# A change to a kernel

A Trainium2 kernel in raw Bass. Each change is traced through the code before it is run; then its result is given, and at the end why.

## The inputs

From the reference program:

~~~python
kernel_name = 'mk_macaron_d1_jaxref_r8_813a41'
~~~

The reference program's inputs, by name, type and shape:

~~~text
L0_attn_x: float32 [16, 512, 128]
L0_attn_Wq: float32 [128, 128]
L0_attn_bq: float32 [128]
L0_attn_Wk: float32 [128, 128]
L0_attn_bk: float32 [128]
L0_attn_Wv: float32 [128, 128]
L0_attn_bv: float32 [128]
L0_attn_Wo: float32 [128, 128]
L0_attn_bo: float32 [128]
L0_attn_head_mask: float32 [16]
L0_ffn_gate_w: float32 [8, 128]
L0_ffn_w_gate: float32 [8, 128, 176]
L0_ffn_w_up: float32 [8, 128, 176]
L0_ffn_w_down: float32 [8, 176, 128]
L0_ffn_sw_gate: float32 [128, 352]
L0_ffn_sw_up: float32 [128, 352]
L0_ffn_sw_down: float32 [352, 128]
~~~

## The kernel

This version passes the check below. Parts that the changes do not touch are left out, as marked.

~~~python
import concourse.bass as bass
from concourse import mybir
from contextlib import ExitStack
F32 = mybir.dt.float32
F32R = mybir.dt.float32r
BF16 = mybir.dt.bfloat16
ALU = mybir.AluOpType
ACT = mybir.ActivationFunctionType
AX = mybir.AxisListType
P = 128
D = 128
E, F, FS = 8, 176, 352
ROUTED, HID = E * F, E * F + FS
TILES = -(-HID // P)
RTILES = ROUTED // P
S = 512
NT = S // P
# ... lines 18 to 24 left out
PRODUCTS = ((0, 0), (0, 1), (1, 0))
# ... lines 26 to 30 left out
X_USES = ("m1", "o3", "norm", "out", "m2", "o0", "v", "x", "m3", "o1", "q", "k", "m0", "o2")
EPS = 1e-5
TOPK_EPS = 1e-20
SCALE = 2.5
# ... lines 35 to 45 left out
    def half(self, per, more=0):
        const = (self.k // 2) * per + more
        return const if isinstance(self.j, int) else self.j * per + const
    def step(self, n):
        return Turn(self.j, self.k + n)
    def of(self, dram):
        return dram[self.k] if isinstance(self.j, int) else dram[self.j * 2 + self.k]
def need(eng, sem, value):
    if isinstance(value, int) and value <= 0:
        return
    eng.wait_ge(sem, value)
# ... lines 57 to 67 left out
def setup(nc, dram, w, feed):
    with ExitStack() as ctx:
# ... lines 70 to 72 left out
        down = sb("down_full", [P, TILES, D])
        wq, wk = sb("wq_full", [P, D]), sb("wk_full", [P, D])
        wo, mask_rows = sb("wo_full", [P, D]), sb("mask_rows", [P, 1])
        selector = sb("selector_full", [PARTS * E, P])
# ... lines 77 to 82 left out
        bank = ctx.enter_context(nc.psum_tensor("p_setup", [P, S], F32))
        begin, second = Turn(0, 0), Turn(0, 1)
# ... lines 85 to 95 left out
        def _(sp):
            feed.load_in(sp, begin)
            feed.load_in(sp, second)
            sp.dma_start(w.gate_w[:], dram["gate_w_t"]).then_inc(gate_w_loaded, 16)
            sp.dma_start(w.rank[:], dram["rank"]).then_inc(rank_loaded, 16)
# ... lines 101 to 111 left out
            for dst, name in ((w.bv, "bv"), (w.bo, "bo")):
                sp.dma_start(dst[:], dram[name].rearrange("(a n) -> a n", a=1)
                             .to_broadcast([P, dram[name].shape[0]])).then_inc(attn_loaded, 16)
            sp.wait_ge(attn_loaded, 16 * 7)
        @block.tensor
        def _(pe):
            pe.wait_ge(ident_loaded, 16)
            feed.prep_transpose(pe, bank, begin)
            feed.prep_transpose(pe, bank, second)
            pe.wait_ge(gate_w_loaded, 16)
            feed.prep_logits(pe, bank, begin)
        @block.scalar
        def _(act):
# ... lines 125 to 135 left out
            feed.norm_apply(act, second)
            for n, (loaded, value, full, high, _) in enumerate(splits):
                act.wait_ge(loaded, value)
                nc.scalar.activation(high, full, ACT.Copy).then_inc(high_done, 1)
                if n == 0:
                    feed.xt_copy(act, bank, begin)
                    feed.xt_copy(act, bank, second)
# ... lines 143 to 157 left out
        def _(dve):
# ... lines 159 to 161 left out
            feed.norm_stats(dve, second)
            for part in range(3):
                feed.norm_var(dve, begin, part)
            for n, (_, _, full, high, low) in enumerate(splits):
                dve.wait_ge(high_done, n + 1)
                nc.vector.tensor_tensor(low, full, high.bitcast(F32), ALU.subtract).then_inc(low_done, 1)
                if n == 0:
# ... lines 169 to 172 left out
                    nc.vector.tensor_copy(w.selector[0:PARTS * E, :], selector[:])
                if n == 1:
                    dve.wait_ge(rank_loaded, 16)
                    for part in range(feed.EARLY_PARTS):
                        feed.route(dve, bank, begin, part)
            dve.wait_ge(attn_loaded, 16 * 7)
            nc.vector.tensor_scalar(w.wo[:], wo[:], mask_rows[:], None, ALU.mult)
            dve.wait_ge(low_done, len(splits))
class NormBuffers:
    def __init__(self, sb):
        self.stats = sb("stats", [P, NT, 6])
        self.mean_sum, self.mean_diff, self.m2 = sb("mean_sum", [P, NT]), sb("mean_diff", [P, NT]), sb("m2", [P, NT])
        self.mean, self.diff2, self.var_within = sb("mean", [P, NT]), sb("diff2", [P, NT]), sb("var_within", [P, NT])
        self.var_eps, self.rstd = sb("var_eps", [P, NT]), sb("rstd", [P, NT])
def normalisation(nc, dve, x_in, xn, n, x_in_loaded, stats_done, var_ready, rstd_ready, normed, xn_turned):
    V = nc.vector
    STEPS = 3
    def norm_stats(b):
# ... lines 191 to 193 left out
        last.then_inc(stats_done, 1)
    def norm_var(b):
        even_mean, even_m2, odd_mean, odd_m2 = (n.stats[:, :, i] for i in (1, 2, 4, 5))
        dve.wait_ge(stats_done, b.count(STEPS, 1))
        V.tensor_tensor(n.mean_sum[:], even_mean, odd_mean, ALU.add)
        V.tensor_tensor(n.mean_diff[:], even_mean, odd_mean, ALU.subtract)
        V.tensor_tensor(n.m2[:], even_m2, odd_m2, ALU.add).then_inc(stats_done, 1)
        dve.wait_ge(stats_done, b.count(STEPS, 2))
        V.tensor_scalar(n.mean[:], n.mean_sum[:], 0.5, None, ALU.mult)
        V.scalar_tensor_tensor(n.diff2[:], n.mean_diff[:], 0.25, n.mean_diff[:], ALU.mult, ALU.mult)
        V.tensor_scalar(n.var_within[:], n.m2[:], 1.0 / D, EPS, ALU.mult, ALU.add).then_inc(stats_done, 1)
        dve.wait_ge(stats_done, b.count(STEPS, 3))
        need(dve, rstd_ready, b.count(1))
        V.tensor_tensor(n.var_eps[:], n.diff2[:], n.var_within[:], ALU.add).then_inc(var_ready, 1)
    def norm_apply(b):
        dve.wait_ge(rstd_ready, b.count(1, 1))
        need(dve, xn_turned, b.count(1))
        for t in range(NT):
            last = V.tensor_scalar(xn[:, t, :], x_in[b.par][:, t, :], n.mean[:, t:t + 1],
                                   n.rstd[:, t:t + 1], ALU.subtract, ALU.mult)
        last.then_inc(normed, 1)
    return norm_stats, norm_var, norm_apply
def statistics(nc, dve, x_in, n, x_in_loaded, stats_done, var_ready, applied, steps_applied):
    V = nc.vector
    STEPS = 3
    def norm_stats(b):
# ... lines 220 to 222 left out
        last.then_inc(stats_done, 1)
    def norm_var(b):
        even_mean, even_m2, odd_mean, odd_m2 = (n.stats[:, :, i] for i in (1, 2, 4, 5))
        dve.wait_ge(stats_done, b.count(STEPS, 1))
        V.tensor_tensor(n.mean_sum[:], even_mean, odd_mean, ALU.add)
        V.tensor_tensor(n.mean_diff[:], even_mean, odd_mean, ALU.subtract)
        V.tensor_tensor(n.m2[:], even_m2, odd_m2, ALU.add).then_inc(stats_done, 1)
        dve.wait_ge(stats_done, b.count(STEPS, 2))
        need(dve, applied, b.count(steps_applied))
        V.tensor_scalar(n.mean[:], n.mean_sum[:], 0.5, None, ALU.mult)
        V.scalar_tensor_tensor(n.diff2[:], n.mean_diff[:], 0.25, n.mean_diff[:], ALU.mult, ALU.mult)
        V.tensor_scalar(n.var_within[:], n.m2[:], 1.0 / D, EPS, ALU.mult, ALU.add).then_inc(stats_done, 1)
        dve.wait_ge(stats_done, b.count(STEPS, 3))
        V.tensor_tensor(n.var_eps[:], n.diff2[:], n.var_within[:], ALU.add).then_inc(var_ready, 1)
    return norm_stats, norm_var
class AttentionFront:
    NORM_STEPS = 3
    PACK_DMA = (2 * len(PRODUCTS) + MAX_PARTS) * 16
    def __init__(self, nc, ctx, w, src):
# ... lines 242 to 245 left out
        self.x_in = pair(sb, "x_in", [P, NT, D])
        self.centred, self.xn = sb("centred", [P, NT, D]), sb("xn", [P, NT, D])
# ... lines 248 to 253 left out
        self.stats_done, self.var_ready, self.norm_step = sem("stats_done"), sem("var_ready"), sem("norm_step")
# ... lines 255 to 262 left out
    def pack_block(self, sp, b, o, c):
        part = PRODUCTS[c][o == "k"]
        sp.wait_ge((self.high_ready, self.low_ready)[part][o], b.count(1, 1))
        sp.dma_start(self.w.pack[o][b.par][c:P:STEP, :, :].bitcast(F32), (self.high, self.low)[part][o][:].bitcast(F32))\
            .then_inc(self.packed[b.par], 16)
    def clear_max_rows(self, sp, b):
        for m in range(MAX_PARTS):
            sp.dma_start(self.w.pack["q"][b.par][max_row(m):P:ROWS, :, :].bitcast(F32),
                         self.w.zero_rows[:].unsqueeze(1).to_broadcast([QUAD, NQ, S])).then_inc(self.packed[b.par], 16)
    def turn_x(self, pe, bank, b, n):
        need(pe, self.x_bank_drained, n)
        pe.wait_ge(self.norm_step, b.count(self.NORM_STEPS, self.NORM_STEPS))
        for t in range(NT):
            last = self.nc.tensor.transpose(bank[:, t * P:(t + 1) * P], self.xn[:, t, :], self.w.ident[:])
        last.then_inc(self.x_bank_filled, 1)
    def project_qk(self, pe, bank, b, weights, n):
# ... lines 279 to 281 left out
        matmul(bank[:], weights[0][:], self.xt_high[:], start=True, stop=False)
        matmul(bank[:], weights[1][:], self.xt_high[:], start=False, stop=False)
        matmul(bank[:], weights[0][:], self.xt_low[:], start=False, stop=True).then_inc(self.x_bank_filled, 1)
    def project_v(self, pe, bank, n):
        pe.wait_ge(self.x_bank_drained, n)
        for t in range(NT):
            last = self.nc.tensor.matmul(bank[:, t * P:(t + 1) * P], self.xt[:, t * P:(t + 1) * P], self.w.wv[:],
                                         start=True, stop=True)
        last.then_inc(self.x_bank_filled, 1)
    def x_copy(self, act, bank, b, n):
        act.wait_ge(self.x_bank_filled, n + 1)
        need(act, self.xt_low_ready, b.count(1))
        self.nc.scalar.activation(self.xt[:], bank[:], ACT.Copy).then_inc(self.x_bank_drained, 1)
# ... lines 295 to 297 left out
    def operand(self, act, bank, b, o, bias, n):
        act.wait_ge(self.x_bank_filled, n + 1)
        need(act, self.low_ready[o], b.count(1))
        self.nc.scalar.activation(self.full[o][:], bank[:], ACT.Identity, bias=bias[:])\
# ... lines 302 to 307 left out
    def centre(self, pool, b):
        per_row = self.norm.mean[:].unsqueeze(2).to_broadcast([P, NT, D])
        pool.wait_ge(self.var_ready, b.count(1, 1))
        self.nc.gpsimd.tensor_tensor(self.centred[:], self.x_in[b.par][:], per_row, ALU.subtract)\
            .then_inc(self.norm_step, 1)
    def root(self, pool, b):
        pool.wait_ge(self.var_ready, b.count(1, 1))
        self.nc.gpsimd.tensor_tensor(self.norm.rstd[:], self.norm.var_eps[:], self.w.minus_half[:, 0:NT], ALU.pow)\
            .then_inc(self.norm_step, 1)
    def scale(self, pool, b, turned):
        per_row = self.norm.rstd[:].unsqueeze(2).to_broadcast([P, NT, D])
        pool.wait_ge(self.norm_step, b.count(self.NORM_STEPS, 2))
        need(pool, self.x_bank_filled, turned)
        self.nc.gpsimd.tensor_tensor(self.xn[:], self.centred[:], per_row, ALU.mult).then_inc(self.norm_step, 1)
    def x_rest(self, pool, b):
        pool.wait_ge(self.xt_high_ready, b.count(1, 1))
        self.nc.gpsimd.tensor_tensor(self.xt_low[:], self.xt[:], self.xt_high[:].bitcast(F32),
                                     ALU.subtract).then_inc(self.xt_low_ready, 1)
    def operand_low(self, pool, b, o):
        pool.wait_ge(self.high_ready[o], b.count(1, 1))
        self.nc.gpsimd.tensor_tensor(self.low[o][:], self.full[o][:], self.high[o][:].bitcast(F32), ALU.subtract)\
            .then_inc(self.low_ready[o], 1)
    def values(self, dve, bank, b, n):
        w = self.w
        dve.wait_ge(self.x_bank_filled, n + 1)
        self.nc.vector.tensor_tensor(w.values[b.par][:, :, :, 0:HD],
                                     bank[:].rearrange("p (t h d) -> p t h d", t=NT, d=HD),
                                     w.bv[:].rearrange("p (h d) -> p h d", d=HD).unsqueeze(1)
                                     .to_broadcast([P, NT, HEADS, HD]), ALU.add).then_inc(self.x_bank_drained, 1)
class FeedBuffers:
    def __init__(self, nc, ctx):
# ... lines 339 to 341 left out
        self.x_in = pair(sb, "x_in", [P, NT, D])
        self.xn = pair(sb, "xn", [P, NT, D])
# ... lines 344 to 346 left out
        self.moment = {n: sb(n, [P, NT2]) for n in
                       ("mean_sum", "mean_diff", "m2", "mean", "diff2", "var_within", "var_eps", "rstd", "shift")}
        self.small = {n: sb(n, [P, NT2, E]) for n in
                      ("z", "tanh", "first_ranks", "first", "z2", "is_second", "second_ranks", "second",
                       "chosen", "denominator", "exps", "inverse", "scores", "picked", "combine", "rest")}
        self.one = {n: sb(n, [P, NT2]) for n in
                    ("top", "first_rank", "top2", "second_rank", "total", "total_inv", "sum2", "sum2_eps", "sum2_inv")}
        self.combine_parts = sb("combine_parts", [P, NT2, PARTS * E], BF16)
class Feed:
    ROUTE_PARTS = (2, 2, 2, 2, 3, 2, 2, 2, 2, 2, 2, 3)
    ROUTE_STEPS = sum(ROUTE_PARTS)
    EARLY_PARTS = 5
    STATS_STEPS = 4
    def __init__(self, nc, ctx, name, w, buffers, src):
        self.nc, self.w = nc, w
        sem = lambda n: ctx.enter_context(nc.semaphore(f"{name}_{n}"))
        pair = lambda make, n, *a: [make(f"{n}{i}", *a) for i in range(2)]
        self.x_in, self.xn, self.xt = buffers.x_in, buffers.xn, buffers.xt
        self.xt_high, self.xt_low, self.stats = buffers.xt_high, buffers.xt_low, buffers.stats
        self.moment, self.small, self.one = buffers.moment, buffers.small, buffers.one
        self.combine_parts = buffers.combine_parts
        self.x_in_loaded = pair(sem, "x_in_loaded")
        self.stats_done, self.var_ready, self.rstd_ready = sem("stats_done"), sem("var_ready"), sem("rstd_ready")
        self.shift_ready = sem("shift_ready")
        self.normed, self.xn_turned, self.xt_copied = sem("normed"), sem("xn_turned"), sem("xt_copied")
        self.xt_high_ready, self.xt_low_ready = sem("xt_high_ready"), sem("xt_low_ready")
        self.logits_ready, self.z_ready, self.tanh_ready = sem("logits_ready"), sem("z_ready"), sem("tanh_ready")
# ... lines 374 to 379 stand in the diff
    def prep_transpose(self, pe, bank, b):
        pe.wait_ge(self.normed, b.count(1, 1))
        if b.par == 0:
            need(pe, self.combine_copied, b.half(1))
        else:
            pe.wait_ge(self.xt_copied, b.count(1))
        for t in range(NT):
            last = self.nc.tensor.transpose(bank[:, t * P:(t + 1) * P], self.xn[b.par][:, t, :], self.w.ident[:])
        last.then_inc(self.xn_turned, 1)
    def prep_logits(self, pe, bank, b):
        pe.wait_ge(self.xt_copied, b.count(1, 2))
        for t in range(2 * NT):
            half, cols = t // NT, slice(t % NT * P, (t % NT + 1) * P)
            last = self.nc.tensor.matmul(bank[:, t * E:(t + 1) * E], self.xt[half][:, cols],
                                    self.w.gate_w[:], start=True, stop=True)
        last.then_inc(self.logits_ready, 1)
    def norm_apply(self, act, b):
        act.wait_ge(self.shift_ready, b.half(1, 1))
        need(act, self.xn_turned, b.count(1, -1))
        for t in range(NT):
            at = b.par * NT + t
            last = self.nc.scalar.activation(self.xn[b.par][:, t, :], self.x_in[b.par][:, t, :], ACT.Identity,
                                        bias=self.moment["shift"][:, at:at + 1], scale=self.moment["rstd"][:, at:at + 1])
        last.then_inc(self.normed, 1)
    def xt_copy(self, act, bank, b):
        act.wait_ge(self.xn_turned, b.count(1, 1))
        need(act, self.logits_ready, b.half(1))
        need(act, self.xt_low_ready, b.count(1, -1))
        self.nc.scalar.activation(self.xt[b.par][:], bank[:], ACT.Copy).then_inc(self.xt_copied, 1)
    def xt_split(self, act, b):
        act.wait_ge(self.xt_copied, b.count(1, 1))
        self.nc.scalar.activation(self.xt_high[b.par][:], self.xt[b.par][:], ACT.Copy).then_inc(self.xt_high_ready, 1)
    def tanh(self, act, b):
        act.wait_ge(self.z_ready, b.half(1, 1))
        self.nc.scalar.activation(self.small["tanh"][:], self.small["z"][:], ACT.Tanh, scale=0.5).then_inc(self.tanh_ready, 1)
    def rstd_duo(self, pool, b):
        pool.wait_ge(self.var_ready, b.half(1, 1))
        need(pool, self.normed, b.count(1))
        self.nc.gpsimd.tensor_tensor(self.moment["rstd"][:], self.moment["var_eps"][:], self.w.minus_half[:],
                                ALU.pow).then_inc(self.rstd_ready, 1)
    def xt_rest(self, pool, b):
        pool.wait_ge(self.xt_high_ready, b.count(1, 1))
        self.nc.gpsimd.tensor_tensor(self.xt_low[b.par][:], self.xt[b.par][:], self.xt_high[b.par][:].bitcast(F32),
                                ALU.subtract).then_inc(self.xt_low_ready, 1)
    def norm_stats(self, dve, b):
        V = self.nc.vector
        dve.wait_ge(self.x_in_loaded[b.par], b.half(16, 16))
# ... lines 427 to 514 stand in the diff
    PART_RING = 7
    NT2 = 2 * NT
    with ExitStack() as ctx:
        sb = lambda n, shape, dt=F32: ctx.enter_context(nc.sbuf_tensor(f"{name}_{n}", shape, dt))
        pb = lambda n, shape=(P, S): ctx.enter_context(nc.psum_tensor(f"{name}_{n}", list(shape), F32))
        sem = lambda n: ctx.enter_context(nc.semaphore(f"{name}_{n}"))
        pair = lambda make, n, *a: [make(f"{n}{i}", *a) for i in range(2)]
        x_res = pair(sb, "x_res", [P, NT, D])
        x_out = pair(sb, "x_out", [P, NT, D])
        combine_t = sb("combine_t", [P, 2, S], BF16)
        silu = pair(sb, "silu", [P, S])
        gated = pair(sb, "gated", [P, S])
        hidden = [sb(f"hidden{i}", [P, S]) for i in range(RING)]
        hid_high = [sb(f"hid_high{i}", [P, S], F32R) for i in range(PART_RING)]
        hid_low = [sb(f"hid_low{i}", [P, S], F32R) for i in range(PART_RING)]
        yt = sb("yt", [P, S])
        p_gate, p_up = pair(pb, "p_gate"), pair(pb, "p_up")
        p_spread = pb("p_spread")
        p_y = pair(pb, "p_y")
        p_prep = pb("p_prep")
        x_res_loaded, stored = pair(sem, "x_res_loaded"), pair(sem, "stored")
        zeroed = sem("zeroed")
        gate_ready, up_ready, spread_ready = sem("gate_ready"), sem("up_ready"), sem("spread_ready")
        silu_ready, gated_ready, weighted_ready = sem("silu_ready"), sem("gated_ready"), sem("weighted_ready")
        high_ready, low_ready, down_done = sem("high_ready"), sem("low_ready"), sem("down_done")
        y_copied, y_turned, out_ready = sem("y_copied"), sem("y_turned"), sem("out_ready")
        xt_high, xt_low = feed.xt_high, feed.xt_low
        xt_low_ready, combine_turned, combine_copied = feed.xt_low_ready, feed.combine_turned, feed.combine_copied
# ... lines 543 to 549 left out
        part = lambda turn, f: (turn.par * TILES + f) % PART_RING
# ... lines 551 to 553 left out
        def _(sp):
            def batch(b, first, last):
# ... lines 556 to 569 left out
                if not first:
# ... lines 571 to 579 left out
        def _(pe):
# ... lines 581 to 584 left out
            def prep_combine(b):
                pe.wait_ge(feed.route_step, b.half(feed.ROUTE_STEPS, feed.ROUTE_STEPS))
                out = p_prep[:].bitcast(BF16)
                for t in range(NT2):
                    last = nc.tensor.transpose(out[0:PARTS * E, t * P:(t + 1) * P],
# ... lines 590 to 599 left out
            def spread(b):
                need(pe, weighted_ready, b.count(RTILES))
                pe.wait_ge(combine_copied, b.half(1, 1))
                nc.tensor.matmul(p_spread[:], w.selector[:], combine_t[:, b.par, :],
                                 start=True, stop=True).then_inc(spread_ready, 1)
            def down(b, f):
                n, s = width(f), part(b, f)
# ... lines 607 to 616 left out
            def batch(b, first, last):
                pe.wait_ge(xt_low_ready, b.count(1, 1))
                for f in range(TILES):
# ... lines 620 to 622 left out
                    elif not first:
                        down(b.step(-1), TILES + f - LAG)
                    if f == (1 if first else 0):
                        if first:
                            prep_combine(b)
                        spread(b)
                    if f == 6 and not first:
                        final_transpose(b.step(-1))
                    if followed(b) and b.par == 0:
                        if f == 8:
                            feed.prep_transpose(pe, p_prep, b.step(2))
                        if f == 10:
                            feed.prep_transpose(pe, p_prep, b.step(3))
                        if f == 12:
                            feed.prep_logits(pe, p_prep, b.step(2))
# ... lines 638 to 641 left out
            def front_piece(at):
                c, d = following
                if at == 10:
                    pe.wait_ge(combine_copied, NB // 2)
                    front.turn_x(pe, p_prep, c, 0)
                if at == 15:
                    front.project_qk(pe, p_prep, c, w.wq, 1)
                if at == 17:
                    front.project_qk(pe, p_prep, c, w.wk, 2)
                if at == 18:
                    front.project_v(pe, p_prep, 3)
                if at == 20:
                    front.turn_x(pe, p_prep, d, 4)
                if at == 25:
                    front.project_qk(pe, p_prep, d, w.wq, 5)
                if at == 26:
                    front.project_qk(pe, p_prep, d, w.wk, 6)
# ... lines 659 to 665 left out
        def _(act):
            def combine_copy(b):
                act.wait_ge(combine_turned, b.half(1, 1))
                need(act, spread_ready, b.count(1))
                nc.scalar.activation(combine_t[0:PARTS * E, :, :].rearrange("p b s -> p (b s)"),
                                     p_prep[:].bitcast(BF16)[0:PARTS * E, :], ACT.Copy).then_inc(combine_copied, 1)
# ... lines 672 to 676 left out
            def high_tile(b, f):
# ... lines 678 to 682 left out
                need(act, down_done, b.count(TILES, f + 1 - PART_RING))
                nc.scalar.activation(hid_high[part(b, f)][0:n, :], hidden[s][0:n, :], ACT.Copy).then_inc(high_ready, 1)
            def y_copy(b):
                act.wait_ge(down_done, b.count(TILES, TILES))
                need(act, y_turned, b.count(1))
                nc.scalar.activation(yt[:], p_y[b.par][:], ACT.Copy).then_inc(y_copied, 1)
            def batch(b, first, last):
                for f in range(TILES):
                    silu_tile(b, f)
                    if first and f == 1:
                        combine_copy(b)
                    if f > 0:
                        high_tile(b, f - 1)
                    elif not first:
                        high_tile(b.step(-1), TILES - 1)
                    if f == 5 and not first:
                        y_copy(b.step(-1))
                    if f == 4 and not last:
                        need(act, up_ready, b.step(1).count(TILES, -TILES))
                        feed.xt_split(act, b.step(1))
                    if followed(b) and b.par == 0:
                        if f == 6:
                            feed.norm_apply(act, b.step(2))
                        if f == 7:
                            feed.norm_apply(act, b.step(3))
                        if f == 9:
                            feed.xt_copy(act, p_prep, b.step(2))
                        if f == 11:
                            feed.xt_copy(act, p_prep, b.step(3))
                    if followed(b) and b.par == 1:
                        if f == 1:
                            feed.tanh(act, b.step(1))
                        if f == 13:
                            combine_copy(b.step(1))
                    front_piece(front_slot(b, f))
            def front_piece(at):
                c, d = following
                if at == 11:
                    front.x_copy(act, p_prep, c, 0)
                if at == 12:
                    front.x_split(act, 0)
                if at == 16:
                    front.operand(act, p_prep, c, "q", w.bq, 1)
                if at == 17:
                    front.operand_high(act, c, "q", 1)
                if at == 18:
                    front.operand(act, p_prep, c, "k", w.bk, 2)
                if at == 19:
                    front.operand_high(act, c, "k", 2)
                if at == 21:
                    front.x_copy(act, p_prep, d, 4)
                if at == 22:
                    front.x_split(act, 4)
                if at == 25:
                    front.operand(act, p_prep, d, "q", w.bq, 5)
                if at == 26:
                    front.operand_high(act, d, "q", 5)
                if at == 27:
                    front.operand(act, p_prep, d, "k", w.bk, 6)
            feed.tanh(act, Turn(0, 0))
            all_batches(act, batch)
            high_tile(Turn(0, NB - 1), TILES - 1)
            if front:
# ... lines 746 to 748 left out
        def _(pool):
            def low_tile(b, f):
                n, s, r = width(f), slot(b, f), part(b, f)
                pool.wait_ge(high_ready, b.count(TILES, f + 1))
                nc.gpsimd.tensor_tensor(hid_low[r][0:n, :], hidden[s][0:n, :],
                                        hid_high[r][0:n, :].bitcast(F32), ALU.subtract).then_inc(low_ready, 1)
            def batch(b, first, last):
                for f in range(TILES):
                    if f > 0:
                        low_tile(b, f - 1)
                    elif not first:
# ... lines 760 to 765 left out
            def front_piece(at):
# ... lines 767 to 771 left out
                if at == 8:
                    front.scale(pool, c, 0)
# ... lines 774 to 779 left out
                if at == 16:
                    front.scale(pool, d, 1)
# ... lines 782 to 795 left out
        def _(dve):
            V = nc.vector
            def gated_tile(b, f):
                n, s = width(f), slot(b, f)
                dve.wait_ge(silu_ready, b.count(TILES, f + 1))
                dve.wait_ge(up_ready, b.count(TILES, f + 1))
                if f < RTILES:
                    out = gated[f % 2]
                else:
                    need(dve, low_ready, b.count(TILES, f + 1 - RING))
                    out = hidden[s]
                V.tensor_tensor(out[0:n, :], silu[f % 2][0:n, :], p_up[f % 2][0:n, :], ALU.mult).then_inc(gated_ready, 1)
            def weighted_tile(b, f):
                dve.wait_ge(gated_ready, b.count(TILES, f + 1))
                dve.wait_ge(spread_ready, b.count(1, 1))
                need(dve, low_ready, b.count(TILES, f + 1 - RING))
                V.tensor_tensor(hidden[slot(b, f)][:], gated[f % 2][:], p_spread[:], ALU.mult).then_inc(weighted_ready, 1)
            def residual(b):
                dve.wait_ge(y_turned, b.count(1, 1))
                dve.wait_ge(x_res_loaded[b.par], b.half(16, 16))
                need(dve, stored[b.par], b.half(16))
                V.scalar_tensor_tensor(x_out[b.par][:], p_y[b.par][:].rearrange("p (t d) -> p t d", d=D), 0.5,
                                       x_res[b.par][:], ALU.mult, ALU.add).then_inc(out_ready, 1)
            def batch(b, first, last):
                for f in range(TILES):
                    if 0 < f <= RTILES:
                        weighted_tile(b, f - 1)
                    gated_tile(b, f)
                    if f == 7 and not first:
                        residual(b.step(-1))
                    if followed(b) and b.par == 0:
# ... lines 827 to 840 stand in the diff
                if at == 2:
                    front_stats(c)
                if at == 3:
                    front_var(c)
                if at == 11:
                    front_stats(d)
                if at == 13:
                    front_var(d)
                if at == 19:
                    front.values(dve, p_prep, c, 3)
            if front:
                front_stats, front_var = statistics(nc, dve, front.x_in, front.norm, front.x_in_loaded,
                                                    front.stats_done, front.var_ready, front.norm_step,
                                                    front.NORM_STEPS)
            for part in range(feed.EARLY_PARTS, len(feed.ROUTE_PARTS)):
                feed.route(dve, p_prep, Turn(0, 0), part)
            all_batches(dve, batch)
            residual(Turn(0, NB - 1))
def attention(nc, w, front, feed, src, dst):
    UNITS = NQ * NT
    AHEAD = 8
    PAIRS = 2 * UNITS
    RING = 4 * QUAD
    MAX_DMA = MAX_PARTS * 16
    MAX_SPLIT = MAX_PARTS
    inv_sqrt = 1.0 / HD ** 0.5
    with ExitStack() as ctx:
        sb = lambda n, shape, dt=F32: ctx.enter_context(nc.sbuf_tensor(f"attn_{n}", shape, dt))
        pb = lambda n, shape=(P, S): ctx.enter_context(nc.psum_tensor(f"attn_{n}", list(shape), F32))
        sem = lambda n: ctx.enter_context(nc.semaphore(f"attn_{n}"))
        pair = lambda make, n, *a: [make(f"{n}{i}", *a) for i in range(2)]
        x_res = pair(sb, "x_res", [P, NT, D])
        x_bias = sb("x_bias", [P, NT, D])
        x_out = pair(sb, "x_out", [P, NT, D])
# ... lines 875 to 878 left out
        exps = [sb(f"exps{i}", [P, 2, S]) for i in range(RING // 2)]
        o_raw = pair(sb, "o_raw", [P, S])
        sums_inv = sb("sums_inv", [P, NT, QUAD])
        o_norm = sb("o_norm", [P, NT, D])
# ... lines 883 to 951 left out
        def _(pe):
# ... lines 953 to 975 left out
            def times_values(b, u):
# ... lines 977 to 984 left out
                for h in range(QUAD):
                    last = nc.tensor.matmul(p_o[h * COLS:(h + 1) * COLS, :],
                                            values[b.par][:, t, g * QUAD + h, :],
                                            exps[(2 * u + h // 2) % len(exps)][:, h % 2, :], start=t == 0, stop=t == NT - 1,
# ... lines 989 to 1033 left out
            def pieces(b, u, is_first, is_last):
# ... lines 1035 to 1044 left out
                if u == 5:
                    turn_max(b, 2, uses(b, "m2"))
# ... lines 1047 to 1064 left out
                if u == 14:
                    if is_last:
                        pe.wait_ge(feed.z_ready, 1)
# ... lines 1068 to 1090 left out
        def _(act):
# ... lines 1092 to 1096 left out
            def exponential(b, n):
                act.wait_ge(exp_tile, b.count(PAIRS, n + 1))
                need(act, pv_done, b.count(UNITS, (n - len(exps)) // 2 + 1))
                nc.scalar.activation(exps[n % len(exps)][:], score_bank("exp", b, n)[:], ACT.Exp, scale=inv_sqrt)\
# ... lines 1101 to 1126 left out
            def pieces(b, u, half, is_first):
# ... lines 1128 to 1137 left out
                if now == (5, 1):
                    copy_max(b, 2, uses(b, "m2"))
# ... lines 1140 to 1165 left out
        def _(pool):
            G = nc.gpsimd
            def split_max(b, g, turned):
# ... lines 1169 to 1171 left out
                G.tensor_tensor(out[:, 0, :, :], neg_max[g % 2][:], w.zeros[:], ALU.add).then_inc(max_split, 1)
                pool.wait_ge(max_split, b.count(MAX_SPLIT * NQ, MAX_SPLIT * g + 1))
                G.tensor_tensor(out[:, 1, :, :], neg_max[g % 2][:], out[:, 0, :, :].bitcast(F32), ALU.subtract)\
# ... lines 1175 to 1181 left out
            def add_bias(b, drained):
                pool.wait_ge(x_res_loaded[b.par], b.half(16, 16))
                need(pool, x_bank_drained, drained)
                G.tensor_tensor(x_bias[:], x_res[b.par][:], w.bo[:].unsqueeze(1).to_broadcast([P, NT, D]),
                                ALU.add).then_inc(bias_ready, 1)
            def batch(b, is_first, is_last):
# ... lines 1188 to 1192 left out
                if there(e):
                    front.centre(pool, e)
                    front.root(pool, e)
                    front.scale(pool, e, 5 if is_first else uses(a, "x") + 1)
                split_max(b, 2, uses(a, "m0") + 1 if not is_first else FIRST_USES.index("m0") + 1)
                add_bias(b, 0 if is_first else uses(b, "out") + 1)
                pack_max(b, 2, uses(b, "m2") + 1)
# ... lines 1200 to 1205 left out
                if there(c):
                    split_max(c, 0, uses(b, "m2") + 1)
# ... lines 1208 to 1218 left out
        def _(dve):
            V = nc.vector
            norm_stats, norm_var = statistics(nc, dve, front.x_in, front.norm, front.x_in_loaded,
                                              front.stats_done, front.var_ready, front.norm_step,
                                              front.NORM_STEPS)
            def take_max(b, u, half):
# ... lines 1225 to 1230 left out
                V.tensor_reduce(neg_max[g % 2][:, j:j + 2, t], score_bank("max", b, n)[:], AX.X, ALU.max,
# ... lines 1232 to 1235 left out
            def normalise(b, g, n):
                quads = p_x[:].rearrange("p (t h c) -> p t h c", t=NT, c=COLS)
                dve.wait_ge(x_bank_filled, n + 1)
                V.reciprocal(sums_inv[:], quads[:, :, :, HD]).then_inc(sums_inverted, 1)
                dve.wait_ge(sums_inverted, b.count(NQ, g + 1))
                out = o_norm[:, :, g * QUAD * HD:(g + 1) * QUAD * HD].rearrange("p t (h d) -> p t h d", d=HD)
                V.tensor_tensor(out, quads[:, :, :, 0:HD], sums_inv[:].unsqueeze(3)
                                .to_broadcast([P, NT, QUAD, HD]), ALU.mult).then_inc(x_bank_drained, 1)
            def residual(b, n):
# ... lines 1245 to 1247 left out
                V.tensor_tensor(x_out[b.par][:], p_x[:].rearrange("p (t d) -> p t d", d=D), x_bias[:],
                                ALU.add).then_inc(x_bank_drained, 1)
# ... lines 1250 to 1259 left out
            def feed_pieces(now):
# ... lines 1261 to 1265 left out
                if now in steps:
                    feed.norm_var(dve, following[0], steps[now])
                part = 2 * (now[0] - 12) + now[1]
                if 0 <= part < feed.EARLY_PARTS:
                    feed.route(dve, p_x, following[0], part)
            def pieces(b, now, is_first):
                a, c, e = b.step(-1), b.step(1), b.step(2)
                if there(e):
                    if now == (2, 0):
                        norm_stats(e)
                    if now == (3, 0):
                        norm_var(e)
# ... lines 1278 to 1297 left out
class Weights:
    def __init__(self, nc, ctx):
        sb = lambda name, shape, dt=F32: ctx.enter_context(nc.sbuf_tensor(name, shape, dt))
        both = lambda name, shape: [sb(f"{name}_high", shape, F32R), sb(f"{name}_low", shape, F32R)]
        self.gate, self.up = both("gate", [P, HID]), both("up", [P, HID])
        self.down = both("down", [P, TILES, D])
        self.wq, self.wk = both("wq", [P, D]), both("wk", [P, D])
        self.wv, self.wo = sb("wv", [P, D]), sb("wo", [P, D])
        self.bq, self.bk, self.bv, self.bo = sb("bq", [P, 1]), sb("bk", [P, 1]), sb("bv", [P, D]), sb("bo", [P, D])
        self.gate_w = sb("gate_w", [P, E])
        self.rank = sb("rank", [P, NT, E])
# ... lines 1309 to 1315 left out
def program(nc, dram, out):
    after_ffn = nc.dram_tensor("after_ffn", [NB * S, D], F32, kind="Internal").ap()
    after_attn = nc.dram_tensor("after_attn", [NB * S, D], F32, kind="Internal").ap()
# ... lines 1319 to 1324 left out
        feed = Feed(nc, ctx, "ffn1", w, buffers, x)
# ... lines 1326 to 1330 left out
def kernel(**inputs):
# ... lines 1332 to 1343 left out
    arrays["rank"] = np.ascontiguousarray(np.broadcast_to(np.arange(E, 0, -1, dtype=np.float32), (P, NT, E)))
    tile_units = P // E
    units = lambda a: a.reshape(E, -1, RTILES, tile_units, a.shape[-1])
    by_tile = lambda a: units(a.transpose(0, 2, 1)[:, None]).transpose(4, 2, 0, 3, 1).reshape(D, ROUTED)
    arrays |= {"w_gate": by_tile(data["w_gate"]), "w_up": by_tile(data["w_up"]),
               "w_down": data["w_down"].reshape(E, RTILES, tile_units, D).transpose(0, 2, 1, 3).reshape(P, RTILES, D)}
    expert = np.arange(P) // tile_units
    arrays["selector"] = (np.arange(PARTS * E)[:, None] % E == expert[None, :]).astype(np.float32)
# ... lines 1352 to 1355 left out
    out = nc.dram_tensor("out", (NB, S, D), F32, kind="ExternalOutput").ap()
# ... lines 1357 to 1359 left out
~~~

## The check

Each version is built for the chip and then run in the instruction-level simulator with its race detector on. The run must end, and the outputs must be finite and agree with the reference within bounds. A version can fail by a data race, a semaphore race, a deadlock, NaN or inf, wrong values, a read of memory that it has not written, or a refusal by the build. The simulator fills memory that was never written with NaN and refuses most reads of bytes that still belong to an earlier tile.

## Change 1, to the kernel above

~~~diff
--- before.py
+++ after.py
@@ -374,6 +374,20 @@
         self.route_step = sem("route_step")
         self.combine_turned, self.combine_copied = sem("combine_turned"), sem("combine_copied")
         self.src_b = src.rearrange("(b p t) d -> b p t d", p=P, t=NT)
+    WIDE_IN_BANK = {"z": 1, "z2": 2, "is_second": 3, "second": 4, "chosen": 5, "denominator": 6, "inverse": 3,
+                    "combine": 2, "rest": 1}
+    NARROW_IN_BANK = {"first_rank": 0, "second_rank": 1, "total_inv": 2, "sum2": 3, "sum2_inv": 4,
+                      "mean_sum": 5, "m2": 6, "mean": 7, "var_within": 0}
+    def wide(self, name, bank):
+        if bank is None or name not in self.WIDE_IN_BANK:
+            return self.small[name][:]
+        at = self.WIDE_IN_BANK[name] * 2 * NT * E
+        return bank[:, at:at + 2 * NT * E].rearrange("p (t e) -> p t e", e=E)
+    def narrow(self, name, bank):
+        if bank is None or name not in self.NARROW_IN_BANK:
+            return (self.one[name] if name in self.one else self.moment[name])[:]
+        at = 7 * 2 * NT * E + self.NARROW_IN_BANK[name] * 2 * NT
+        return bank[:, at:at + 2 * NT]
     def load_in(self, sp, b):
         need(sp, self.normed, b.count(1, -1))
         sp.dma_start(self.x_in[b.par][:], b.of(self.src_b)).then_inc(self.x_in_loaded[b.par], 16)
@@ -427,88 +441,92 @@
         for t in range(NT):
             last = V.bn_stats(self.stats[:, b.par * NT + t, :], self.x_in[b.par][:, t, :])
         last.then_inc(self.stats_done, 1)
-    def norm_var(self, dve, b, part):
-        V, m = self.nc.vector, self.moment
+    def norm_var(self, dve, b, part, kept=None):
+        V, m = self.nc.vector, lambda name: self.narrow(name, kept)
         even_mean, even_m2, odd_mean, odd_m2 = (self.stats[:, :, i] for i in (1, 2, 4, 5))
         if part == 0:
             dve.wait_ge(self.stats_done, b.half(self.STATS_STEPS, 2))
-            V.tensor_tensor(m["mean_sum"][:], even_mean, odd_mean, ALU.add)
-            V.tensor_tensor(m["mean_diff"][:], even_mean, odd_mean, ALU.subtract)
-            V.tensor_tensor(m["m2"][:], even_m2, odd_m2, ALU.add).then_inc(self.stats_done, 1)
+            if kept is not None:
+                need(dve, self.combine_copied, b.half(1))
+            V.tensor_tensor(m("mean_sum"), even_mean, odd_mean, ALU.add)
+            V.tensor_tensor(m("mean_diff"), even_mean, odd_mean, ALU.subtract)
+            V.tensor_tensor(m("m2"), even_m2, odd_m2, ALU.add).then_inc(self.stats_done, 1)
         if part == 1:
             dve.wait_ge(self.stats_done, b.half(self.STATS_STEPS, 3))
             need(dve, self.shift_ready, b.half(1))
-            V.tensor_scalar(m["mean"][:], m["mean_sum"][:], 0.5, None, ALU.mult)
-            V.scalar_tensor_tensor(m["diff2"][:], m["mean_diff"][:], 0.25, m["mean_diff"][:], ALU.mult, ALU.mult)
-            V.tensor_scalar(m["var_within"][:], m["m2"][:], 1.0 / D, EPS, ALU.mult, ALU.add
+            V.tensor_scalar(m("mean"), m("mean_sum"), 0.5, None, ALU.mult)
+            V.scalar_tensor_tensor(m("diff2"), m("mean_diff"), 0.25, m("mean_diff"), ALU.mult, ALU.mult)
+            V.tensor_scalar(m("var_within"), m("m2"), 1.0 / D, EPS, ALU.mult, ALU.add
                             ).then_inc(self.stats_done, 1)
             dve.wait_ge(self.stats_done, b.half(self.STATS_STEPS, 4))
             need(dve, self.rstd_ready, b.half(1))
-            V.tensor_tensor(m["var_eps"][:], m["diff2"][:], m["var_within"][:], ALU.add).then_inc(self.var_ready, 1)
+            V.tensor_tensor(m("var_eps"), m("diff2"), m("var_within"), ALU.add).then_inc(self.var_ready, 1)
         if part == 2:
             dve.wait_ge(self.rstd_ready, b.half(1, 1))
             need(dve, self.normed, b.count(1))
-            V.scalar_tensor_tensor(m["shift"][:], m["mean"][:], -1.0, m["rstd"][:], ALU.mult, ALU.mult
+            V.scalar_tensor_tensor(m("shift"), m("mean"), -1.0, m("rstd"), ALU.mult, ALU.mult
                                    ).then_inc(self.shift_ready, 1)
-    def route(self, dve, bank, b, part):
-        V, one = self.nc.vector, self.one
-        per_token = lambda a: a[:].unsqueeze(2).to_broadcast([P, 2 * NT, E])
+    def route(self, dve, bank, b, part, kept=None):
+        V = self.nc.vector
+        wide, narrow = (lambda name: self.wide(name, kept)), (lambda name: self.narrow(name, kept))
+        per_token = lambda a: a.unsqueeze(2).to_broadcast([P, 2 * NT, E])
         logits = bank[:, 0:2 * NT * E].rearrange("p (t e) -> p t e", e=E)
-        z, rank = self.small["z"], self.w.rank[:, 0:1, :].to_broadcast([P, 2 * NT, E])
+        z, rank = wide("z"), self.w.rank[:, 0:1, :].to_broadcast([P, 2 * NT, E])
         done = [sum(self.ROUTE_PARTS[:part])]
         def step(instruction):
             instruction.then_inc(self.route_step, 1)
             done[0] += 1
             dve.wait_ge(self.route_step, b.half(self.ROUTE_STEPS, done[0]))
-        small = self.small
         parts = [self.combine_parts[:, :, i * E:(i + 1) * E] for i in range(PARTS)]
-        cw, rest = small["combine"], small["rest"]
+        cw, rest = wide("combine"), wide("rest")
         if part == 0:
             dve.wait_ge(self.logits_ready, b.half(1, 1))
             need(dve, self.tanh_ready, b.half(1))
-            step(V.tensor_reduce(one["top"][:], logits, AX.X, ALU.max))
-            V.tensor_tensor(z[:], logits, per_token(one["top"]), ALU.subtract).then_inc(self.z_ready, 1)
+            step(V.tensor_reduce(narrow("top"), logits, AX.X, ALU.max))
+            if kept is not None:
+                V.tensor_tensor(z, logits, per_token(narrow("top")), ALU.subtract)
+            V.tensor_tensor(self.small["z"][:], logits, per_token(narrow("top")), ALU.subtract).then_inc(self.z_ready, 1)
             dve.wait_ge(self.z_ready, b.half(1, 1))
-            step(V.scalar_tensor_tensor(small["first_ranks"][:], z[:], 0.0, rank, ALU.is_equal, ALU.mult))
+            step(V.scalar_tensor_tensor(wide("first_ranks"), z, 0.0, rank, ALU.is_equal, ALU.mult))
         if part == 1:
-            step(V.tensor_reduce(one["first_rank"][:], small["first_ranks"][:], AX.X, ALU.max))
-            step(V.tensor_tensor(small["first"][:], rank, per_token(one["first_rank"]), ALU.is_equal))
+            step(V.tensor_reduce(narrow("first_rank"), wide("first_ranks"), AX.X, ALU.max))
+            step(V.tensor_tensor(wide("first"), rank, per_token(narrow("first_rank")), ALU.is_equal))
         if part == 2:
-            step(V.scalar_tensor_tensor(small["z2"][:], small["first"][:], -3e38, z[:], ALU.mult, ALU.add))
-            step(V.tensor_reduce(one["top2"][:], small["z2"][:], AX.X, ALU.max))
+            step(V.scalar_tensor_tensor(wide("z2"), wide("first"), -3e38, z, ALU.mult, ALU.add))
+            step(V.tensor_reduce(narrow("top2"), wide("z2"), AX.X, ALU.max))
         if part == 3:
-            step(V.tensor_tensor(small["is_second"][:], small["z2"][:], per_token(one["top2"]), ALU.is_equal))
-            step(V.tensor_tensor(small["second_ranks"][:], small["is_second"][:], rank, ALU.mult))
+            step(V.tensor_tensor(wide("is_second"), wide("z2"), per_token(narrow("top2")), ALU.is_equal))
+            step(V.tensor_tensor(wide("second_ranks"), wide("is_second"), rank, ALU.mult))
         if part == 4:
-            step(V.tensor_reduce(one["second_rank"][:], small["second_ranks"][:], AX.X, ALU.max))
-            step(V.tensor_tensor(small["second"][:], rank, per_token(one["second_rank"]), ALU.is_equal))
-            step(V.tensor_tensor(small["chosen"][:], small["first"][:], small["second"][:], ALU.add))
+            step(V.tensor_reduce(narrow("second_rank"), wide("second_ranks"), AX.X, ALU.max))
+            step(V.tensor_tensor(wide("second"), rank, per_token(narrow("second_rank")), ALU.is_equal))
+            step(V.tensor_tensor(wide("chosen"), wide("first"), wide("second"), ALU.add))
         if part == 5:
             dve.wait_ge(self.tanh_ready, b.half(1, 1))
-            step(V.tensor_scalar(small["denominator"][:], small["tanh"][:], -1.0, 1.0, ALU.mult, ALU.add))
-            step(V.reciprocal(small["inverse"][:], small["denominator"][:]))
+            step(V.tensor_scalar(wide("denominator"), wide("tanh"), -1.0, 1.0, ALU.mult, ALU.add))
+            step(V.reciprocal(wide("inverse"), wide("denominator")))
         if part == 6:
-            step(V.scalar_tensor_tensor(small["exps"][:], small["tanh"][:], 1.0, small["inverse"][:],
+            step(V.scalar_tensor_tensor(wide("exps"), wide("tanh"), 1.0, wide("inverse"),
                                         ALU.add, ALU.mult))
-            step(V.tensor_reduce(one["total"][:], small["exps"][:], AX.X, ALU.add))
+            step(V.tensor_reduce(narrow("total"), wide("exps"), AX.X, ALU.add))
         if part == 7:
-            step(V.reciprocal(one["total_inv"][:], one["total"][:]))
-            step(V.tensor_tensor(small["scores"][:], small["exps"][:], per_token(one["total_inv"]), ALU.mult))
+            step(V.reciprocal(narrow("total_inv"), narrow("total")))
+            step(V.tensor_tensor(wide("scores"), wide("exps"), per_token(narrow("total_inv")), ALU.mult))
         if part == 8:
-            step(V.tensor_tensor(small["picked"][:], small["scores"][:], small["chosen"][:], ALU.mult))
-            step(V.tensor_reduce(one["sum2"][:], small["picked"][:], AX.X, ALU.add))
+            step(V.tensor_tensor(wide("picked"), wide("scores"), wide("chosen"), ALU.mult))
+            step(V.tensor_reduce(narrow("sum2"), wide("picked"), AX.X, ALU.add))
         if part == 9:
-            step(V.tensor_scalar(one["sum2_eps"][:], one["sum2"][:], TOPK_EPS, None, ALU.add))
-            step(V.reciprocal(one["sum2_inv"][:], one["sum2_eps"][:]))
+            step(V.tensor_scalar(narrow("sum2_eps"), narrow("sum2"), TOPK_EPS, None, ALU.add))
+            step(V.reciprocal(narrow("sum2_inv"), narrow("sum2_eps")))
         if part == 10:
-            step(V.scalar_tensor_tensor(cw[:], small["picked"][:], SCALE, per_token(one["sum2_inv"]),
+            step(V.scalar_tensor_tensor(cw, wide("picked"), SCALE, per_token(narrow("sum2_inv")),
                                         ALU.mult, ALU.mult))
             need(dve, self.combine_turned, b.half(1))
-            step(V.tensor_copy(parts[0], cw[:]))
+            step(V.tensor_copy(parts[0], cw))
         if part == 11:
-            step(V.tensor_tensor(rest[:], cw[:], parts[0], ALU.subtract))
-            step(V.tensor_copy(parts[1], rest[:]))
-            step(V.tensor_tensor(parts[2], rest[:], parts[1], ALU.subtract))
+            step(V.tensor_tensor(rest, cw, parts[0], ALU.subtract))
+            step(V.tensor_copy(parts[1], rest))
+            step(V.tensor_tensor(parts[2], rest, parts[1], ALU.subtract))
 def ffn(nc, name, w, feed, src, dst, front=None):
     LAG = 4
     RING = 4
@@ -827,14 +845,14 @@
                         if f < 2:
                             feed.norm_stats(dve, b.step(2 + f))
                         if f in (2, 3):
-                            feed.norm_var(dve, b.step(2), f - 2)
+                            feed.norm_var(dve, b.step(2), f - 2, p_prep)
                         if f == 5:
-                            feed.norm_var(dve, b.step(2), 2)
+                            feed.norm_var(dve, b.step(2), 2, p_prep)
                         if f == 13:
-                            feed.route(dve, p_prep, b.step(2), 0)
+                            feed.route(dve, p_prep, b.step(2), 0, p_prep)
                     if followed(b) and b.par == 1:
                         if f + 1 < len(feed.ROUTE_PARTS):
-                            feed.route(dve, p_prep, b.step(1), f + 1)
+                            feed.route(dve, p_prep, b.step(1), f + 1, p_prep)
                     front_piece(front_slot(b, f))
             def front_piece(at):
                 c, d = following
~~~

### Trace

1. Hunks, in order.
 - `WIDE_IN_BANK` and `NARROW_IN_BANK`, with `wide()` and `narrow()`, return either the old SBUF buffer or a slice of a PSUM bank.
 - `norm_var` gains `kept`. With a bank, `mean_sum`, `m2`, `mean` and `var_within` go there, and one wait on `combine_copied` is added.
 - `route` gains `kept`. Nine [P, 8, 8] and five [P, 8] temporaries go to the bank, and `z` is computed twice.
 - The `ffn` DVE batch passes `p_prep` as `kept` at f = 2, 3, 5, 13 (par 0) and in the par 1 route. Setup, attention and the pre-loop route calls still pass nothing.

2. Bank layout. NT = 4 and E = 8, so one wide slot is 64 fp32 columns. Logits hold 0..63. Wide slots 1..6 hold 64..447. Narrow slots start at 448 with 8 columns each, and index 7 ends at 448 + 64 = 512. That is exactly 2 KiB, one bank, so nothing runs out of bounds. All bank outputs are fp32, so the 4-byte PSUM write rule holds.

3. Do any VectorE instructions now take two PSUM tensors? The Trainium skill's PSUM page says the second would be read as zeros. Each is checked:
 - norm_var: `mean` reads `mean_sum` alone; `diff2` reads `mean_diff`, SBUF; `var_eps` reads `diff2` (SBUF) and `var_within` (PSUM); `shift` reads `mean` (PSUM) and `rstd` (SBUF).
 - Parts 0 to 2: `z` reads logits (PSUM) and `top` (SBUF); `first_ranks` reads `z` and SBUF rank; `first` reads rank and `first_rank` (PSUM); `z2` reads `first` (SBUF) and `z` (PSUM).
 - Parts 3 and 4: `is_second` reads `z2` and `top2` (SBUF); `second_ranks` reads `is_second` and rank; `second` reads rank and `second_rank`; `chosen` reads `first` (SBUF) and `second` (PSUM).
 - Parts 5 to 9: `denominator` reads SBUF tanh; `exps` reads tanh and `inverse` (PSUM); `scores` reads `exps` (SBUF) and `total_inv`; `picked` reads `scores` (SBUF) and `chosen` (PSUM); `sum2_eps` and `sum2_inv` have one input each.
 - Parts 10 and 11: `combine` reads `picked` (SBUF) and `sum2_inv`; `rest` reads `combine` and `parts[0]` (SBUF bf16); `parts[2]` reads `rest` and `parts[1]`.
 Every instruction has at most one PSUM tensor input.

4. Does a non-Vector engine read a moved buffer? GpSimd `rstd_duo` reads `var_eps` and writes `rstd`, neither in the tables. ACT `norm_apply` reads `shift` and `rstd`, both SBUF. ACT `tanh` reads `self.small["z"]`, which the second subtraction still writes with `.then_inc(self.z_ready, 1)`. GpSimd therefore never meets PSUM.

5. Shared slots inside the bank.
 - Wide 1 is `z`, then `rest`. The last read of `z` is `z2` in part 2; `rest` is written in part 11.
 - Wide 2 is `z2`, then `combine`. The last read is `is_second`, part 3; the write is part 10.
 - Wide 3 is `is_second`, then `inverse`: read in part 3, written in part 5.
 - Narrow 0 is `var_within`, then `first_rank`: read at f = 3 by `var_eps`, written in par 1.
 `step()` waits for each instruction's own increment, so these reuses are complete before the overwrite.

6. Same-engine read after write. The Trainium skill's VectorE page says DRAIN does not make this safe. `z` in the bank carries no increment, but the following subtraction carries `z_ready`, and `dve.wait_ge(self.z_ready, b.half(1, 1))` precedes `first_ranks`. VectorE is strict FIFO, and the later write's completion covers the earlier, smaller-index instruction. In `norm_var`, the third instruction's `stats_done` increment (value 3, then 4 of `STATS_STEPS`) covers `mean_sum` and `m2`, then `var_within`. `mean` is written before that fourth increment is waited on, and is read at f = 5. That chain is covered.

7. Can norm_var's first bank write collide with the earlier pair's use of `p_prep`? Take batch (0,0), f = 2, with b.step(2). `half(1)` is (2 // 2)·1 = 1, so DVE waits for `combine_copied` ≥ 1. ACT increments it after reading the transposed parts, itself after `combine_turned`. Both the PE writes and the ACT read precede. For symbolic j the value is j + 3, the copy of the current pair, done before its spread. The accesses are ordered.

8. Can that new wait hang? `weighted_tile(b, 0)` at DVE f = 1 already waited on `spread_ready`, and PE's `spread` follows `pe.wait_ge(combine_copied, b.half(1, 1))`. On the first batch all route parts run before `all_batches`, so `prep_combine` at PE f = 1 can proceed. The value is already reached when DVE arrives at f = 2. `combine_copied` has one producer, ACT, and only rises, so no other increment can meet the wait.

9. Is `mean` overwritten between f = 3 and f = 5? The next PE user is `prep_transpose` at PE f = 8, which fills all 512 columns. It waits on `normed` `count(1, 1)`. ACT `norm_apply` precedes that with `act.wait_ge(self.shift_ready, b.half(1, 1))`, and `shift` is norm_var's last instruction. However far PE runs ahead of DVE, the transposes start after the last bank read by norm_var.

10. Route part 0 at f = 13. It waits for `logits_ready`. `prep_logits` waited `xt_copied` `count(1, 2)`, so both ACT `xt_copy` reads and both transposes are over. The logits matmuls write columns 0..63 with `start=True`; clearing written bits leaves data alone, and the DVE slots are written later anyway. Logits are read twice, and `z` at 64..127 does not cover them.

11. Par 1 batch, f = 0..10, runs parts 1..11; TILES = 14, so all 11 fit. Who else touches `p_prep` meanwhile? `prep_combine` waits `route_step` at the full `ROUTE_STEPS`, the sum 10·2 + 2·3 = 26, reached when `parts[2]` completes. ACT `combine_copy` at f = 13 waits `combine_turned`. The call site of `prep_combine` in par 1 is left out, but its own wait orders it wherever it stands. PE `final_transpose` is left out too; `y_copy` and `residual` show its data in `p_y`.

12. Front pieces use `p_prep` from slot 10. PE waits `combine_copied` ≥ `NB // 2` before `turn_x`, which puts every pair's route and copy behind it. No later pair exists then, so no kept slot is live.

13. Mixed storage across calls. Early parts in setup and attention use no `kept`, and the pre-loop parts 5..11 use none either, so both sides are SBUF. Later pairs run norm_var and all twelve parts with `p_prep`. No name is written in one place and read in the other.

14. API forms: `per_token` now unsqueezes an AP that `narrow` returns in both branches, and `cw` and `z` dropped their extra `[:]` consistently. Space is unchanged.

15. Weighing. The riskiest access is `mean_sum` and `m2` being written into a bank that ACT and PE share, closed by `need(dve, self.combine_copied, b.half(1))` before and by the `shift_ready` to `normed` chain after. The two-PSUM-input hazard is avoided on every instruction. No fault was found on the printed lines, so the forecast is that the version passes.

Verdict before the run: it passes the check (chance of passing: 91 in 100).

### Result

The version passed the check.

## Why change 1 passed

A near version failed with a data race:

~~~text
PsumBankConflict: PSUM bank conflict (core 0): DVE READ(ffn1_p_prep) and the earlier Activation WRITE(ffn1_p_prep) both use PSUM bank 7, partitions 0-31, and nothing orders them: the earlier instruction is Activation instruction #67 and engine DVE is only synchronized with Activation instructions through #65.
Prior Instruction I-2108 : ACT Activation wait:S[ffn1_z_ready]>=2 out=[dt.float32@ffn1_p_prep_set+384:[[512, 128], [1, 64]]] in=[dt.float32@ffn1_p_prep_set+64:[[512, 128], [1, 64]], 0, 0.5, 0] func=ActivationFunctionType.Tanh  update:S[ffn1_tanh_ready]++1
[cut]
~~~

From that version to this one:

~~~diff
--- before.py
+++ after.py
@@ -375,5 +375,6 @@
         self.combine_turned, self.combine_copied = sem("combine_turned"), sem("combine_copied")
         self.src_b = src.rearrange("(b p t) d -> b p t d", p=P, t=NT)
-    WIDE_IN_BANK = {"z": 1, "z2": 2, "is_second": 3, "second": 4, "chosen": 5, "tanh": 6, "combine": 2, "rest": 1}
+    WIDE_IN_BANK = {"z": 1, "z2": 2, "is_second": 3, "second": 4, "chosen": 5, "denominator": 6, "inverse": 3,
+                    "combine": 2, "rest": 1}
     NARROW_IN_BANK = {"first_rank": 0, "second_rank": 1, "total_inv": 2, "sum2": 3, "sum2_inv": 4,
                       "mean_sum": 5, "m2": 6, "mean": 7, "var_within": 0}
@@ -423,7 +424,7 @@
         act.wait_ge(self.xt_copied, b.count(1, 1))
         self.nc.scalar.activation(self.xt_high[b.par][:], self.xt[b.par][:], ACT.Copy).then_inc(self.xt_high_ready, 1)
-    def tanh(self, act, b, kept=None):
+    def tanh(self, act, b):
         act.wait_ge(self.z_ready, b.half(1, 1))
-        self.nc.scalar.activation(self.wide("tanh", kept), self.wide("z", kept), ACT.Tanh, scale=0.5).then_inc(self.tanh_ready, 1)
+        self.nc.scalar.activation(self.small["tanh"][:], self.small["z"][:], ACT.Tanh, scale=0.5).then_inc(self.tanh_ready, 1)
     def rstd_duo(self, pool, b):
         pool.wait_ge(self.var_ready, b.half(1, 1))
@@ -483,5 +484,7 @@
             need(dve, self.tanh_ready, b.half(1))
             step(V.tensor_reduce(narrow("top"), logits, AX.X, ALU.max))
-            V.tensor_tensor(z, logits, per_token(narrow("top")), ALU.subtract).then_inc(self.z_ready, 1)
+            if kept is not None:
+                V.tensor_tensor(z, logits, per_token(narrow("top")), ALU.subtract)
+            V.tensor_tensor(self.small["z"][:], logits, per_token(narrow("top")), ALU.subtract).then_inc(self.z_ready, 1)
             dve.wait_ge(self.z_ready, b.half(1, 1))
             step(V.scalar_tensor_tensor(wide("first_ranks"), z, 0.0, rank, ALU.is_equal, ALU.mult))
@@ -727,5 +730,5 @@
                     if followed(b) and b.par == 1:
                         if f == 1:
-                            feed.tanh(act, b.step(1), p_prep)
+                            feed.tanh(act, b.step(1))
                         if f == 13:
                             combine_copy(b.step(1))
~~~

The easiest place to break is route part 0, at the handoff to ScalarE. Once `z_ready` rises and ACT reaches it at f = 1, `tanh` may run on ACT while DVE goes on through part 2 in `p_prep`. DVE waits for this pair's `tanh_ready` only in part 5; the wait in part 0 is for the earlier pair's. Disjoint columns do not help: the Trainium skill's PSUM page says two engines may not access one bank and quadrant at once, reads included.

The near version gave ACT `self.wide("z", kept)` and `self.wide("tanh", kept)`. Its message shows the Tanh with input at column 64 and output at column 384 of `ffn1_p_prep`, waiting for `z_ready` ≥ 2, as Activation instruction #67. DVE was synchronized only through #65. The DVE instruction is cut off; it is likely one of the reads in part 2.

Here `self.small["tanh"][:], self.small["z"][:]` keep ACT in SBUF. The second subtraction fills that SBUF `z` and carries the increment, while the bank's `z` serves DVE alone. `tanh` has left `WIDE_IN_BANK`, so parts 5 and 6 read it from SBUF too. Before and after the DVE work the bank is handed over by `combine_copied`, by `shift_ready` then `normed`, by `logits_ready`, and by `route_step` then `combine_turned`.

On a chip. No chip run of this version is shown, and a pass in the simulator leaves that open.

The trace in hindsight. The forecast was right. Step 4 held the deciding fact, that `tanh` reads `self.small["z"]`, but used it to clear GpSimd. It never said that ACT would otherwise meet DVE in the bank, and step 11 asked who else touches `p_prep` without naming `tanh`. Step 15 put the risk at `mean_sum` and `m2` instead.

Step 5 is false for `var_within`: "`step()` waits for each instruction's own increment, so these reuses are complete". Its last reader, `var_eps`, increments `var_ready`, not `route_step`; the `rstd_ready` wait in part 2 of `norm_var` closes that reuse. Step 10 miscounts: with `kept` given, three instructions read the logits, the reduction into `top` and the two subtractions; its ordering argument is not affected.

Step 11's call site of `prep_combine` and `final_transpose`, and step 12's slot placement, rested on left-out lines; the pass settles those for the simulator.

To carry over. When temporaries move into a shared PSUM bank, list every engine that reads or writes each one, and check that no other engine touches the bank between its handoff semaphore and the next wait back, even at different columns.
